# A change to a kernel

A Trainium2 kernel in Tile for eight cores. Each change is traced through the code before it is run; then its result is given, and at the end why.

## The inputs

From the reference program:

~~~python
kernel_name = 'mk_cond_resid_d2_seqx_r4_c43050'
~~~

The reference program's inputs, by name, type and shape, before any split over the cores:

~~~text
x: bfloat16 [64, 64, 256]
cond_1024: bfloat16 [64, 256]
L0_cond_W_q: bfloat16 [256, 256]
L0_cond_b_q: bfloat16 [256]
L0_cond_W_kv: bfloat16 [256, 512]
L0_cond_b_kv: bfloat16 [512]
L0_cond_no_op_k: bfloat16 [1, 16, 1, 16]
L0_cond_no_op_v: bfloat16 [1, 16, 1, 16]
L0_cond_W_proj: bfloat16 [256, 256]
L0_cond_b_proj: bfloat16 [256]
L1_cond_W_z: bfloat16 [256, 256]
L1_cond_U_z: bfloat16 [256, 256]
L1_cond_C_z: bfloat16 [256, 256]
L1_cond_b_z: bfloat16 [256]
L1_cond_W_r: bfloat16 [256, 256]
L1_cond_U_r: bfloat16 [256, 256]
L1_cond_C_r: bfloat16 [256, 256]
L1_cond_b_r: bfloat16 [256]
L1_cond_W: bfloat16 [256, 256]
L1_cond_U: bfloat16 [256, 256]
L1_cond_C: bfloat16 [256, 256]
L1_cond_b: bfloat16 [256]
~~~

## The kernel

This version passes the check below.

~~~python
import ml_dtypes
import numpy as np
from concourse import mybir
BF = mybir.dt.bfloat16
F32 = mybir.dt.float32
ALU = mybir.AluOpType
ACTF = mybir.ActivationFunctionType
ET = mybir.EngineType
T = 64
NB = 8
CH = 16
NCH = T // CH
BIG = -1.0e30
SHIPS = [(0, 16), (16, 32), (32, 48), (48, 56), (56, 60), (60, 63), (63, 64)]
SEM_OF = [0, 0, 0, 1, 2, 3, 4]
SUBS = [(0, 8), (8, 16), (16, 32), (32, 48), (48, 64)]
BEGINS = [2, 7, 16, 32]
def input_shard_spec():
    eight = ("core_a", "core_b", "hbm")
    return {"x": (eight, None, None), "cond_1024": (eight, None)}
def constants():
    p = np.arange(128)[:, None]
    b = np.arange(8)[None, :]
    head = (p // 16 == b).astype(float)
    one = (p == b).astype(float)
    big = np.where((p < NB) & (p != b), BIG, 0.0)
    sv = (p == 1) * 1.0 - (p == 2)
    neg = (p == 0) * -1.0
    v0 = (p == 2) * 1.0
    pad = np.zeros((128, 5))
    return np.concatenate([head, one, big, sv, neg, v0, pad], 1).astype(ml_dtypes.bfloat16)
def kernel(tc, ins, outs):
    nc = tc.nc
    with (
        tc.sbuf_pool(name="w", bufs=1) as wp,
        tc.psum_pool(name="ps", bufs=1) as pp,
    ):
        body(tc, nc, ins, outs[0], wp, pp)
def body(tc, nc, ins, out, wp, pp):
    act, dve, pe, pool, sp = nc.scalar, nc.vector, nc.tensor, nc.gpsimd, nc.sync
    def sb(name, shape, dt=BF):
        return wp.tile(shape, dt, name=name, tag=name)
    def bank(name):
        return pp.tile([128, 512], F32, name=name, tag=name)
    RB = [bank(f"rb{m}") for m in range(2)]
    HB = [bank(f"hb{m}") for m in range(2)]
    ZB = [bank(f"zb{i}") for i in range(2)]
    actp, scr = bank("actp"), bank("scr")
    cst_d = nc.inline_tensor(constants(), name="gru_constants")
    cst = sb("cst", [128, 32])
    hmask, one8, am8 = cst[:, 0:8], cst[:, 8:16], cst[:, 16:24]
    c_sv, c_neg, c_v0, c_e0 = cst[:, 24:25], cst[:, 25:26], cst[:, 26:27], cst[:, 8:9]
    ones, ident = sb("ones", [128, 128]), sb("ident", [128, 128])
    amask = sb("amask", [128, NB, 16])
    condp = sb("condp", [128, 256])
    condT = sb("condT", [128, 2, NB])
    xrow = [sb(f"xrow{c}", [128, 256]) for c in range(NCH)]
    wk, wv = sb("wk", [128, 2, 256]), sb("wv", [128, 2, 256])
    wq, wpj = sb("wq", [128, 2, 256]), sb("wpj", [128, 2, 256])
    W = {g: sb(f"W{g}", [128, 2, 256]) for g in "zrh"}
    C = {g: sb(f"C{g}", [128, 2, 256]) for g in "zrh"}
    U = {g: sb(f"U{g}", [128, 2, 256]) for g in "zrh"}
    ra, rk, rq, rp = (sb(n, [128, 256]) for n in ("ra", "rk", "rq", "rp"))
    rg = {g: sb(f"rg{g}", [128, 256]) for g in "zrh"}
    v0c = sb("v0c", [128, 2])
    bqc, cvec = sb("bqc", [128, 2], F32), sb("cvec", [128, 2], F32)
    vT = {g: sb(f"vT{g}", [128, 2, NB]) for g in "zrh"}
    bd = [[sb(f"bd{s}{m}", [128, NB, 16]) for m in range(2)] for s in range(2)]
    xT = [sb(f"xT{c}", [128, 2, 128]) for c in range(NCH)]
    qT = [sb(f"qT{c}", [128, 2, 128]) for c in range(NCH)]
    wm = [sb(f"wm{c}", [128, 128]) for c in range(NCH)]
    x1T = [sb(f"x1T{c}", [128, 2, 128]) for c in range(NCH)]
    P = [sb(f"P{m}", [128, 128]) for m in range(2)]
    k2 = lambda ap: ap.rearrange("(k p) n -> p k n", p=128)
    row = lambda ap: ap.unsqueeze(0)
    hw = lambda ap: ap.rearrange("a h b d -> (a h b d)")
    flat = lambda t: t[:].rearrange("p b h -> p (b h)")
    tb = lambda ap: ap.rearrange("p (t b) -> p t b", b=NB)
    names = {"z": "_z", "r": "_r", "h": ""}
    def loadx(eng, c):
        eng.dma_start(out=xrow[c][:, :],
                      in_=ins["x"][:, c * CH:(c + 1) * CH, :].rearrange("b t d -> t b d"))
    def mm(o, l, r, start=False):
        pe.matmul(o, l, r, start=start, stop=False, skip_group_check=True)
    def half(w, k, m):
        return w[:, k, m * 128:(m + 1) * 128]
    def rhalf(r, m):
        return r[:, m * 128:(m + 1) * 128]
    def steps(col, n):
        return col.unsqueeze(1).to_broadcast([128, n, NB])
    region = tc.manual_schedule(engines={ET.PE, ET.Activation, ET.DVE, ET.SP, ET.Pool})
    region.__enter__()
    dve.memset(ra[:], 0.0)
    dve.memset(condp[:], 0.0)
    dve.memset(rq[:], 0.0)
    act.preload_act_table(ACTF.Sigmoid)
    sp.dma_start(out=wv[:], in_=k2(ins["L0_cond_W_kv"][:, 256:512]))
    act.dma_start(out=cst[:], in_=cst_d[:, :])
    sp.dma_start(out=condp[0:NB, :], in_=ins["cond_1024"][:, :])
    sp.dma_start(out=wq[:], in_=k2(ins["L0_cond_W_q"]))
    sp.dma_start(out=rq[0:1, :], in_=row(ins["L0_cond_b_q"][:]))
    sp.dma_start(out=wk[:], in_=k2(ins["L0_cond_W_kv"][:, 0:256]))
    sp.dma_start(out=wpj[:], in_=k2(ins["L0_cond_W_proj"]))
    for g in "zhr":
        sp.dma_start(out=C[g][:], in_=k2(ins["L1_cond_C" + names[g]]))
        sp.dma_start(out=W[g][:], in_=k2(ins["L1_cond_W" + names[g]]))
    for g in "rhz":
        sp.dma_start(out=U[g][:], in_=k2(ins["L1_cond_U" + names[g]]))
    for c in range(1, NCH):
        loadx(sp, c)
    dve.memset(rk[:], 0.0)
    dve.memset(ones[:], 1.0)
    for s in (1, 0):
        for m in range(2):
            dve.memset(bd[s][m][:], 0.0)
    dve.memset(rp[:], 0.0)
    for g in "zhr":
        dve.memset(rg[g][:], 0.0)
    loadx(pool, 0)
    pool.dma_start(out=ra[0:2, :], in_=ins["L0_cond_b_kv"][:].rearrange("(a n) -> a n", a=2))
    pool.dma_start(out=ra[2:3, :], in_=row(hw(ins["L0_cond_no_op_v"])))
    pool.dma_start(out=rk[0:1, :], in_=row(hw(ins["L0_cond_no_op_k"])))
    pool.affine_select(ident[:], ones[:], [[-1, 128]], ALU.is_equal, 0.0, base=0, channel_multiplier=1)
    pool.dma_start(out=rp[0:1, :], in_=row(ins["L0_cond_b_proj"][:]))
    for g in "zhr":
        pool.dma_start(out=rg[g][0:1, :], in_=row(ins["L1_cond_b" + names[g]][:]))
    act.copy(amask[:], am8.unsqueeze(2).to_broadcast([128, NB, 16]))
    N0 = SUBS[0][1] * NB
    lo, hi = slice(0, N0), slice(N0, 128)
    T0 = SUBS[0][1]
    km = lambda ap: ap.rearrange("p (m b) -> p m b", m=2)
    def kv(s, o):
        for m in range(2):
            for k in range(2):
                mm(o[:, m, :], half((wk, wv)[s], k, m), condT[:, k, :], start=(m == 0 and k == 0))
            extra = ((ra, c_e0), (rk, c_neg)) if s == 0 else ((ra, c_sv),)
            for r, col in extra:
                mm(o[:, m, :], rhalf(r, m), col.to_broadcast([128, NB]))
    def block_diag(s, o):
        for m in range(2):
            dve.tensor_tensor(bd[s][m][:, :, 8 * m:8 * m + 8],
                              o[:, m].unsqueeze(2).to_broadcast([128, NB, 8]),
                              hmask.unsqueeze(1).to_broadcast([128, NB, 8]), ALU.mult)
    def cond_part(g, o):
        for m in range(2):
            for k in range(2):
                mm(o[:, m, :], half(C[g], k, m), condT[:, k, :], start=(m == 0 and k == 0))
            mm(o[:, m, :], rhalf(rg[g], m), c_e0.to_broadcast([128, NB]))
    def proj_out(g, m, c):
        t0, t1 = SUBS[c]
        if g == "z":
            v = ZB[t0 // 32][:].rearrange("p (t m b) -> p t m b", m=2, b=NB)
            return v[:, t0 % 32:t0 % 32 + t1 - t0, m, :]
        return tb((RB if g == "r" else HB)[m][:, t0 * NB:t1 * NB])
    def cols(c):
        t0, t1 = SUBS[c]
        return t0 // CH, slice((t0 % CH) * NB, (t0 % CH + t1 - t0) * NB)
    def direct_c(g):
        for m in range(2):
            o = proj_out(g, m, 0)
            for k in range(2):
                mm(o, half(C[g], k, m), steps(condT[:, k, :], T0), start=(k == 0 and not (g == "z" and m)))
    def direct_b(g):
        for m in range(2):
            mm(proj_out(g, m, 0), rhalf(rg[g], m), steps(c_e0.to_broadcast([128, NB]), T0))
    ctp = km(scr[:, 0:16])
    for k in range(2):
        mm(ctp[:, k, :], rhalf(condp, k), one8, start=(k == 0))
    dve.tensor_copy(condT[:], ctp)
    xtp = actp[:, 0:128].bitcast(BF).rearrange("p (k n) -> p k n", k=2)
    for k in range(2):
        pe.transpose(xtp[:, k, :], rhalf(xrow[0], k), ident[:])
    act.copy(xT[0][:, :, lo], xtp[:, :, lo])
    act.copy(xT[0][:, :, hi], xtp[:, :, hi])
    kvp = [km(RB[1][:, 0:16]), km(RB[0][:, 0:16])]
    kv(1, kvp[1])
    block_diag(1, kvp[1])
    qb = [ZB[0][:, 0:N0], ZB[1][:, 0:N0]]
    for m in range(2):
        for k in range(2):
            mm(qb[m], half(wq, k, m), xT[0][:, k, lo], start=(k == 0))
        mm(qb[m], rhalf(rq, m), c_e0.to_broadcast([128, N0]))
    act.copy(qT[0][:, 0, lo], qb[0])
    dve.tensor_copy(qT[0][:, 1, lo], qb[1])
    kv(0, kvp[0])
    block_diag(0, kvp[0])
    for m in range(2):
        mm(scr[:, 16 + m:17 + m], rhalf(ra, m), c_v0)
    dve.tensor_copy(v0c[:], scr[:, 16:18])
    Pp = [HB[m][:, 0:128] for m in range(2)]
    for m in range(2):
        for k in range(2):
            mm(Pp[m], flat(bd[1][k]), half(wpj, k, m), start=(k == 0))
    act.copy(P[0][:], Pp[0])
    dve.tensor_copy(P[1][:], Pp[1])
    dps = scr[:, 64:64 + N0]
    mm(tb(dps), flat(amask), steps(one8, T0), start=True)
    for k in range(2):
        mm(dps, flat(bd[0][k]), qT[0][:, k, lo])
    act.activation(wm[0][:, lo], dps, ACTF.Sigmoid)
    cp = RB[0][:, 32:34]
    for m in range(2):
        for k in range(2):
            mm(cp[:, m:m + 1], half(wpj, k, m), v0c[:, k:k + 1])
        mm(cp[:, m:m + 1], rhalf(rp, m), c_e0)
    dve.tensor_copy(cvec[:], cp)
    direct_c("z")
    ob = [RB[1][:, 128:128 + N0], ZB[1][:, 128:128 + N0]]
    mm(ob[1], ident[:], xT[0][:, 1, lo], start=True)
    mm(ob[0], P[0][:], wm[0][:, lo], start=True)
    mm(ob[1], P[1][:], wm[0][:, lo])
    dve.scalar_tensor_tensor(x1T[0][:, 0, lo], ob[0], cvec[:, 0:1], xT[0][:, 0, lo],
                             ALU.add, ALU.add)
    act.activation(x1T[0][:, 1, lo], ob[1], ACTF.Identity, bias=cvec[:, 1:2])
    def proj_v(g, m, c, start=False):
        mm(proj_out(g, m, c), ident[:], steps(vT[g][:, m, :], SUBS[c][1] - SUBS[c][0]), start=start)
    def proj_w(g, m, c, ks=(0, 1), start=False):
        i, cs = cols(c)
        for k in ks:
            mm(proj_out(g, m, c), half(W[g], k, m), tb(x1T[i][:, k, cs]), start=start and k == 0)
    direct_b("z")
    direct_c("h")
    direct_b("h")
    for g in "zh":
        for m in range(2):
            proj_w(g, m, 0)
    direct_c("r")
    def sub_tasks(c):
        ci, cs = cols(c)
        n = cs.stop - cs.start
        nt = n // NB
        def area(m):
            return scr[:, 128 * m:128 * m + n]
        pt = scr[:, 0:128].bitcast(BF).rearrange("p (k n) -> p k n", k=2)
        def T_pe():
            for k in range(2):
                pe.transpose(pt[:, k, :], rhalf(xrow[ci], k), ident[:])
        def T_dve():
            dve.tensor_copy(xT[ci][:], pt)
        def q_pe():
            for m in range(2):
                for k in range(2):
                    mm(area(m), half(wq, k, m), xT[ci][:, k, cs], start=(k == 0 and m == 0))
        def q_act():
            for m in range(2):
                act.activation(qT[ci][:, m, cs], area(m), ACTF.Identity, bias=bqc[:, m:m + 1])
        def d_pe():
            mm(tb(area(0)), flat(amask), steps(one8, nt), start=True)
            for k in range(2):
                mm(area(0), flat(bd[0][k]), qT[ci][:, k, cs])
        def d_act():
            act.activation(wm[ci][:, cs], area(0), ACTF.Sigmoid)
        def o_pe():
            mm(area(0), P[0][:], wm[ci][:, cs], start=True)
            mm(area(1), P[1][:], wm[ci][:, cs])
            mm(area(1), ident[:], xT[ci][:, 1, cs])
        def o_dve():
            dve.scalar_tensor_tensor(x1T[ci][:, 0, cs], area(0), cvec[:, 0:1], xT[ci][:, 0, cs],
                                     ALU.add, ALU.add)
        def o_act():
            act.activation(x1T[ci][:, 1, cs], area(1), ACTF.Identity, bias=cvec[:, 1:2])
        def v_pe(g):
            def f():
                for m in range(2):
                    proj_v(g, m, c, start=(g == "z" and m == 0 and SUBS[c][0] == 32))
            return f
        def w_pe(g, *ms, v=False):
            def f():
                for m in ms:
                    if v:
                        proj_v(g, m, c)
                    proj_w(g, m, c)
            return f
        tasks = [(q_pe, None, q_act, v_pe("z")), (d_pe, None, d_act, v_pe("r")), (o_pe, o_dve, o_act, None)]
        if n <= 64:
            return tasks + [(w_pe("h", 0, 1, v=True), None, None, w_pe("z", 0, 1)),
                            (None, None, None, w_pe("r", 0, 1))]
        return [(T_pe, T_dve, None, None)] + tasks + [
            (w_pe("h", 0, v=True), None, None, w_pe("z", 0)),
            (w_pe("h", 1, v=True), None, None, w_pe("z", 1)),
            (None, None, None, w_pe("r", 0)), (None, None, None, w_pe("r", 1))]
    def cond_tasks():
        vp = {g: km(scr[:, 16 * i:16 * i + 16]) for i, g in enumerate("zhr")}
        bqp = scr[:, 64:66]
        def zh_pe():
            for g in "zh":
                cond_part(g, vp[g])
        def zh_dve():
            for g in "zh":
                dve.tensor_copy(vT[g][:], vp[g])
        def r_all():
            cond_part("r", vp["r"])
            for m in range(2):
                mm(bqp[:, m:m + 1], rhalf(rq, m), c_e0)
            act.copy(vT["r"][:], vp["r"])
            act.copy(bqc[:], bqp)
        return [(zh_pe, zh_dve, None, r_all)]
    hT = sb("hT", [128, T, 16], F32)
    last = len(SHIPS) - 1
    yT = sb("yT", [128, 2, T * NB])
    ship_of = [next(i for i, (a, b) in enumerate(SHIPS) if a <= t < b) for t in range(T)]
    yrow = [sb(f"yrow{i}", [128, 256]) for i in range(last + 1)]
    small = [b - a <= 4 for a, b in SHIPS]
    every = [sb(f"every{i}", [8, 8, b - a, 256] if small[i] else [64, b - a, 256])[:]
             for i, (a, b) in enumerate(SHIPS)]
    zt = [sb(f"zt{i}", [128, 16], F32) for i in range(2)]
    bt = [sb(f"bt{i}", [128, 16]) for i in range(2)]
    at = [sb(f"at{i}", [128, 16]) for i in range(2)]
    rh = [sb(f"rh{i}", [128, 16]) for i in range(2)]
    rs, hs = sb("rs", [128, 8], F32), sb("hs", [128, 8], F32)
    ya, yb = sb("ya", [128, 2, 128]), sb("yb", [128, 2, 128])
    for y in (yT, ya, yb):
        pool.memset(y[:], 0.0)
    ract = [actp[:, 0:8], rs[:]]
    hact = [actp[:, 8:16], hs[:]]
    def zv(t):
        return ZB[t // 32][:, (t % 32) * 16:(t % 32 + 1) * 16]
    def rv(B, t, m):
        return B[m][:, t * 8:(t + 1) * 8]
    H2 = [slice(0, 8), slice(8, 16)]
    yp = [RB[m][:, 0:128] for m in range(2)]
    def rec(g, t, v, ks=(0, 1)):
        for k in ks:
            for m in range(2):
                o = zv(t)[:, H2[m]] if g == "z" else rv(RB if g == "r" else HB, t, m)
                mm(o, half(U[g], k, m), v[:, H2[k]])
    def ycols(t):
        a, b = SHIPS[ship_of[t]]
        cols = slice(a * NB, b * NB)
        tile = yT[:, :, cols]
        if ship_of[t] == last:
            tile = (yb if t == T - 1 else ya)[:, :, 128 - (b - a) * NB:128]
        return tile.rearrange("p m (b t) -> p m b t", b=NB)[:, :, :, t - a]
    def y_task(i):
        a, b = SHIPS[i]
        pt = scr[:, 0:128].bitcast(BF).rearrange("p (m n) -> p m n", m=2)
        w0 = b * NB - 128
        rows = slice((a * NB - w0) // 32 * 32, 128)
        def f():
            for m in range(2):
                pe.transpose(pt[:, m, :], yT[:, m, w0:w0 + 128], ident[:])
        def g():
            act.copy(yrow[i][rows, :].rearrange("p (m n) -> p m n", m=2), pt[rows])
        return (f, None, g, None)
    with tc.collective(replica_groups=[list(range(8))], shared_outs=every,
                       sems=SEM_OF[-1] + 1) as cc:
        def ship(i):
            a, b = SHIPS[i]
            n = b - a
            src = yrow[i][128 - n * NB:128, :]
            to = "b R" if small[i] else "(R b)"
            sem = SEM_OF[i]
            incs.setdefault(sem, []).append((i, cc.remote_dma_broadcast_einops(
                every[i], src, remote_sem=cc.sems[sem],
                repeat=f"R (b t) f -> S {to} t f", sizes={"b": NB})))
            if SEM_OF[i:i + 2] == [sem, sem]:
                return
            got = [j for j, _ in incs[sem]]
            cc.wait_inc(cc.sems[sem], sum(inc for _, inc in incs[sem]), acquire=[every[j] for j in got])
            for j in got:
                t0, t1 = SHIPS[j]
                if small[j]:
                    sp.dma_start(out=out[:, t0:t1, :].rearrange("(r b) t d -> b r (t d)", b=NB),
                                 in_=every[j].rearrange("b r t d -> b r (t d)"))
                    continue
                cuts = [t0, t0 + 6, t0 + 11, t1] if t1 - t0 == 16 else [t0, t1]
                for u0, u1 in zip(cuts, cuts[1:]):
                    sp.dma_start(out=out[:, u0:u1, :], in_=every[j][:, u0 - t0:u1 - t0, :])
        incs = {}
        bg, pending = [], []
        for t in range(T):
            i, j = t % 2, (t + 1) % 2
            if t == 1:
                bg = cond_tasks()
            for c, begin in enumerate(BEGINS, 1):
                if t == begin:
                    bg = bg + sub_tasks(c)
            for s, (a, b) in enumerate(SHIPS[:-1]):
                if t == min(b + 1, T - 1):
                    f, _, g, _ = y_task(s)
                    bg = [(None, None, None, lambda: (f(), g())) if t == b else (f, None, g, None)] + bg
                    pending.append(s)
            task = bg.pop(0) if bg else (None,) * 4
            hp = hT[:, t - 1, :] if t else None
            if t:
                rec("r", t, bt[j], (0,))
                rec("r", t, bt[j], (1,))
                for m in range(2):
                    act.activation(ract[m], rv(RB, t, m), ACTF.Sigmoid)
                rec("z", t, bt[j])
            act.activation(zt[i][:], zv(t), ACTF.Sigmoid)
            if task[0]:
                task[0]()
            if t:
                for m in range(2):
                    dve.tensor_tensor(rh[i][:, H2[m]], ract[m], hp[:, H2[m]], ALU.mult)
                dve.scalar_tensor_tensor(at[i][:], zt[i][:], 1.0, hp, ALU.subtract, ALU.mult,
                                         reverse0=True)
            if task[1]:
                task[1]()
            if t:
                rec("h", t, rh[i], (0,))
                rec("h", t, rh[i], (1,))
            for m in range(2):
                act.activation(hact[m], rv(HB, t, m), ACTF.Tanh)
            if task[2]:
                task[2]()
            if t == 0:
                for m in range(2):
                    proj_w("r", m, 0)
                direct_b("r")
            if t and t + 1 < T:
                rec("r", t + 1, at[i])
                rec("z", t + 1, at[i])
            if task[3]:
                task[3]()
            c, s = divmod(t, CH)
            x1 = x1T[c][:, :, s * NB:(s + 1) * NB]
            v2 = lambda ap: ap.rearrange("p (m b) -> p m b", m=2)
            if t == T - 1:
                ya_last = ya[:, :, 128 - (T - SHIPS[-1][0]) * NB:128].rearrange(
                    "p m (b t) -> p m b t", b=NB)[:, :, :, T - 1 - SHIPS[-1][0]]
                dve.tensor_tensor(ya_last, v2(at[i][:]), x1, ALU.add)
                for m in range(2):
                    mm(yp[m], ya[:, m, :], ident[:], start=True)
            for m in range(2):
                dve.tensor_tensor(ycols(t)[:, m] if t == T - 1 else bt[i][:, H2[m]],
                                  hact[m], zt[i][:, H2[m]], ALU.mult)
            if t < T - 1:
                if t:
                    dve.tensor_tensor(hT[:, t, :], bt[i][:], at[i][:], ALU.add)
                else:
                    dve.tensor_copy(hT[:, t, :], bt[i][:])
                pool.tensor_tensor(ycols(t), v2(hT[:, t, :]), x1, ALU.add)
            for s in pending:
                ship(s)
            pending.clear()
        assert not bg
        for m in range(2):
            mm(yp[m], yb[:, m, :], ident[:])
        for m, copy in enumerate((dve.tensor_copy, act.copy)):
            copy(yrow[last][96:128, m * 128:(m + 1) * 128], yp[m][96:128, :])
        ship(last)
    region.__exit__(None, None, None)
~~~

## The check

Each version is built for the chip and then run in the instruction-level simulator with its race detector on. The run must end, and the outputs must be finite and agree with the reference within bounds. A version can fail by a data race, a semaphore race, a deadlock, NaN or inf, wrong values, a read of memory that it has not written, or a refusal by the build. The simulator fills memory that was never written with NaN and refuses most reads of bytes that still belong to an earlier tile. Tile gives a tile its slot at its first write; tiles of one tag take their slots in the order in which the code first writes them, while other ready work may be reordered; a deadlock over slots is found when the kernel is built. The race detector takes semaphore waits and drains, with what follows from them, as order. Queue order serves between TensorE's matmuls and transposes, except in the row-tile case below; on another engine it does not order a compute instruction's write after an earlier compute instruction's read, whatever the distance. It also counts as data races, when nothing orders them, two engines on one PSUM bank and 32-partition quadrant, reads included; two matmuls from different row tiles of one tiling mode into one bank and quadrant; and two Pool instructions in which different Q7 cores both read or both write the same 16 partitions, the cores being counted from each operand's start partition. A wait on an engine's compute instruction covers its earlier compute instructions. Most reads of SBUF or PSUM bytes last written under another tensor's name are refused, padding included.

## Change 1, to the kernel above

~~~diff
--- before.py
+++ after.py
@@ -1,5 +1,3 @@
-import ml_dtypes
-import numpy as np
 from concourse import mybir
 BF = mybir.dt.bfloat16
 F32 = mybir.dt.float32
@@ -10,25 +8,14 @@
 NB = 8
 CH = 16
 NCH = T // CH
-BIG = -1.0e30
+BIG = -2.0 ** 100
 SHIPS = [(0, 16), (16, 32), (32, 48), (48, 56), (56, 60), (60, 63), (63, 64)]
 SEM_OF = [0, 0, 0, 1, 2, 3, 4]
 SUBS = [(0, 8), (8, 16), (16, 32), (32, 48), (48, 64)]
-BEGINS = [2, 7, 16, 32]
+BEGINS = [3, 8, 16, 32]
 def input_shard_spec():
     eight = ("core_a", "core_b", "hbm")
     return {"x": (eight, None, None), "cond_1024": (eight, None)}
-def constants():
-    p = np.arange(128)[:, None]
-    b = np.arange(8)[None, :]
-    head = (p // 16 == b).astype(float)
-    one = (p == b).astype(float)
-    big = np.where((p < NB) & (p != b), BIG, 0.0)
-    sv = (p == 1) * 1.0 - (p == 2)
-    neg = (p == 0) * -1.0
-    v0 = (p == 2) * 1.0
-    pad = np.zeros((128, 5))
-    return np.concatenate([head, one, big, sv, neg, v0, pad], 1).astype(ml_dtypes.bfloat16)
 def kernel(tc, ins, outs):
     nc = tc.nc
     with (
@@ -46,12 +33,12 @@
     HB = [bank(f"hb{m}") for m in range(2)]
     ZB = [bank(f"zb{i}") for i in range(2)]
     actp, scr = bank("actp"), bank("scr")
-    cst_d = nc.inline_tensor(constants(), name="gru_constants")
-    cst = sb("cst", [128, 32])
-    hmask, one8, am8 = cst[:, 0:8], cst[:, 8:16], cst[:, 16:24]
-    c_sv, c_neg, c_v0, c_e0 = cst[:, 24:25], cst[:, 25:26], cst[:, 26:27], cst[:, 8:9]
     ones, ident = sb("ones", [128, 128]), sb("ident", [128, 128])
+    one8, c_e0, c_v0 = ident[:, 0:8], ident[:, 0:1], ident[:, 2:3]
+    hmask = sb("hmask", [128, 8], F32)
     amask = sb("amask", [128, NB, 16])
+    pick = sb("pick", [128, 2])
+    c_sv, c_neg = pick[:, 0:1], pick[:, 1:2]
     condp = sb("condp", [128, 256])
     condT = sb("condT", [128, 2, NB])
     xrow = [sb(f"xrow{c}", [128, 256]) for c in range(NCH)]
@@ -90,15 +77,15 @@
         return col.unsqueeze(1).to_broadcast([128, n, NB])
     region = tc.manual_schedule(engines={ET.PE, ET.Activation, ET.DVE, ET.SP, ET.Pool})
     region.__enter__()
+    dve.memset(ones[:], 1.0)
+    pool.affine_select(ident[:], ones[:], [[-1, 128]], ALU.is_equal, 0.0, base=0, channel_multiplier=1)
+    dve.memset(condp[:], 0.0)
     dve.memset(ra[:], 0.0)
-    dve.memset(condp[:], 0.0)
-    dve.memset(rq[:], 0.0)
     act.preload_act_table(ACTF.Sigmoid)
     sp.dma_start(out=wv[:], in_=k2(ins["L0_cond_W_kv"][:, 256:512]))
-    act.dma_start(out=cst[:], in_=cst_d[:, :])
+    loadx(act, 0)
     sp.dma_start(out=condp[0:NB, :], in_=ins["cond_1024"][:, :])
     sp.dma_start(out=wq[:], in_=k2(ins["L0_cond_W_q"]))
-    sp.dma_start(out=rq[0:1, :], in_=row(ins["L0_cond_b_q"][:]))
     sp.dma_start(out=wk[:], in_=k2(ins["L0_cond_W_kv"][:, 0:256]))
     sp.dma_start(out=wpj[:], in_=k2(ins["L0_cond_W_proj"]))
     for g in "zhr":
@@ -109,22 +96,27 @@
     for c in range(1, NCH):
         loadx(sp, c)
     dve.memset(rk[:], 0.0)
-    dve.memset(ones[:], 1.0)
-    for s in (1, 0):
-        for m in range(2):
-            dve.memset(bd[s][m][:], 0.0)
+    dve.memset(rq[:], 0.0)
     dve.memset(rp[:], 0.0)
     for g in "zhr":
         dve.memset(rg[g][:], 0.0)
-    loadx(pool, 0)
+    dve.memset(amask[:], 0.0)
+    dve.memset(amask[0:NB], BIG)
+    dve.scalar_tensor_tensor(amask[:], one8.unsqueeze(2).to_broadcast([128, NB, 16]), -BIG, amask[:],
+                             ALU.mult, ALU.add)
+    dve.tensor_tensor(c_sv, ident[:, 1:2], c_v0, ALU.subtract)
+    dve.tensor_scalar(c_neg, c_e0, -1.0, None, ALU.mult)
+    dve.tensor_reduce(hmask[:], ident[:].rearrange("p (h d) -> p h d", h=8), mybir.AxisListType.X, ALU.add)
+    for s in (1, 0):
+        for m in range(2):
+            dve.memset(bd[s][m][:], 0.0)
     pool.dma_start(out=ra[0:2, :], in_=ins["L0_cond_b_kv"][:].rearrange("(a n) -> a n", a=2))
     pool.dma_start(out=ra[2:3, :], in_=row(hw(ins["L0_cond_no_op_v"])))
     pool.dma_start(out=rk[0:1, :], in_=row(hw(ins["L0_cond_no_op_k"])))
-    pool.affine_select(ident[:], ones[:], [[-1, 128]], ALU.is_equal, 0.0, base=0, channel_multiplier=1)
+    pool.dma_start(out=rq[0:1, :], in_=row(ins["L0_cond_b_q"][:]))
     pool.dma_start(out=rp[0:1, :], in_=row(ins["L0_cond_b_proj"][:]))
     for g in "zhr":
         pool.dma_start(out=rg[g][0:1, :], in_=row(ins["L1_cond_b" + names[g]][:]))
-    act.copy(amask[:], am8.unsqueeze(2).to_broadcast([128, NB, 16]))
     N0 = SUBS[0][1] * NB
     lo, hi = slice(0, N0), slice(N0, 128)
     T0 = SUBS[0][1]
@@ -179,11 +171,12 @@
     for m in range(2):
         for k in range(2):
             mm(qb[m], half(wq, k, m), xT[0][:, k, lo], start=(k == 0))
+    kv(0, kvp[0])
+    block_diag(0, kvp[0])
+    for m in range(2):
         mm(qb[m], rhalf(rq, m), c_e0.to_broadcast([128, N0]))
     act.copy(qT[0][:, 0, lo], qb[0])
     dve.tensor_copy(qT[0][:, 1, lo], qb[1])
-    kv(0, kvp[0])
-    block_diag(0, kvp[0])
     for m in range(2):
         mm(scr[:, 16 + m:17 + m], rhalf(ra, m), c_v0)
     dve.tensor_copy(v0c[:], scr[:, 16:18])
@@ -280,21 +273,20 @@
             (w_pe("h", 1, v=True), None, None, w_pe("z", 1)),
             (None, None, None, w_pe("r", 0)), (None, None, None, w_pe("r", 1))]
     def cond_tasks():
-        vp = {g: km(scr[:, 16 * i:16 * i + 16]) for i, g in enumerate("zhr")}
-        bqp = scr[:, 64:66]
-        def zh_pe():
-            for g in "zh":
+        vp = {g: km(scr[:, 256 + 16 * i:272 + 16 * i]) for i, g in enumerate("zhr")}
+        bqp = scr[:, 320:322]
+        def zr_pe():
+            for g in "zr":
                 cond_part(g, vp[g])
-        def zh_dve():
-            for g in "zh":
-                dve.tensor_copy(vT[g][:], vp[g])
-        def r_all():
-            cond_part("r", vp["r"])
             for m in range(2):
                 mm(bqp[:, m:m + 1], rhalf(rq, m), c_e0)
+        def zr_act():
+            act.copy(vT["z"][:], vp["z"])
             act.copy(vT["r"][:], vp["r"])
             act.copy(bqc[:], bqp)
-        return [(zh_pe, zh_dve, None, r_all)]
+        def h_dve():
+            dve.tensor_copy(vT["h"][:], vp["h"])
+        return [(zr_pe, None, zr_act, lambda: cond_part("h", vp["h"])), (None, h_dve, None, None)]
     hT = sb("hT", [128, T, 16], F32)
     last = len(SHIPS) - 1
     yT = sb("yT", [128, 2, T * NB])
@@ -370,11 +362,14 @@
         bg, pending = [], []
         for t in range(T):
             i, j = t % 2, (t + 1) % 2
-            if t == 1:
+            if t == 2:
                 bg = cond_tasks()
             for c, begin in enumerate(BEGINS, 1):
                 if t == begin:
-                    bg = bg + sub_tasks(c)
+                    new = sub_tasks(c)
+                    if bg:
+                        new[0] = (new[0][0], bg.pop()[1], *new[0][2:])
+                    bg = bg + new
             for s, (a, b) in enumerate(SHIPS[:-1]):
                 if t == min(b + 1, T - 1):
                     f, _, g, _ = y_task(s)
@@ -387,13 +382,16 @@
                 rec("r", t, bt[j], (1,))
                 for m in range(2):
                     act.activation(ract[m], rv(RB, t, m), ACTF.Sigmoid)
-                rec("z", t, bt[j])
-            act.activation(zt[i][:], zv(t), ACTF.Sigmoid)
+                if t > 1:
+                    rec("z", t, bt[j])
+            if t != 1:
+                act.activation(zt[i][:], zv(t), ACTF.Sigmoid)
             if task[0]:
                 task[0]()
             if t:
                 for m in range(2):
                     dve.tensor_tensor(rh[i][:, H2[m]], ract[m], hp[:, H2[m]], ALU.mult)
+            if t > 1:
                 dve.scalar_tensor_tensor(at[i][:], zt[i][:], 1.0, hp, ALU.subtract, ALU.mult,
                                          reverse0=True)
             if task[1]:
@@ -401,8 +399,14 @@
             if t:
                 rec("h", t, rh[i], (0,))
                 rec("h", t, rh[i], (1,))
+            if t == 1:
+                rec("z", t, bt[j])
             for m in range(2):
                 act.activation(hact[m], rv(HB, t, m), ACTF.Tanh)
+            if t == 1:
+                act.activation(zt[i][:], zv(t), ACTF.Sigmoid)
+                dve.scalar_tensor_tensor(at[i][:], zt[i][:], 1.0, hp, ALU.subtract, ALU.mult,
+                                         reverse0=True)
             if task[2]:
                 task[2]()
             if t == 0:
~~~

### Trace

1. The hunks in order.
- Imports of numpy and ml_dtypes go, and `BIG` becomes `-2.0 ** 100`. `BEGINS` becomes `[3, 8, 16, 32]`, and `constants()` goes.
- `cst` goes. `one8`, `c_e0` and `c_v0` become slices of `ident`; new tiles are `hmask` (F32), `pick` and its slices.
- `ones` and `ident` are made first. x chunk 0 loads from the ACT queue, and the `rq` row loads from Pool.
- DVE builds `amask`, `c_sv`, `c_neg`, `hmask`.
- `kv(0)` and `block_diag(0)` move before the q bias matmuls.
- `cond_tasks` uses `scr` columns 256-303 and 320-321, in two tasks.
- The loop starts those at t=2, merges the second with `sub_tasks(1)`, and at t=1 delays z.

2. Constants. `ident[p,c]` is 1 where p equals c, so `one8` is p==b, `c_e0` is p==0 and `c_v0` is p==2, as in the old table. `ident[:, 1:2]` minus `c_v0` gives +1 at partition 1 and -1 at 2, the old sv. `c_neg` is -1 at partition 0. `hmask` sums `ident[p, 16h:16h+16]`, which is 1 exactly when p//16 is h. Its output is F32 and its input bf16, so no low-precision accumulation arises. No remaining line uses `np`, `ml_dtypes` or `cst`.

3. `amask`. The first memset writes 0 everywhere, and the second writes -2^100 on partitions 0-7. The `scalar_tensor_tensor` adds `one8 * 2^100`. On p==b below 8 the result is -2^100 + 2^100 = 0, exact because powers of two fit bf16. Other entries of partitions 0-7 stay at -2^100, and partitions from 8 up get 0. Could the in-place form hurt? Input and output share one element order and one full pattern, so each element is read before its own write. Both SBUF inputs start at partition 0, so the two-quadrant hazard does not apply. The mask stays finite, and `Sigmoid` of about -1.27e30 is 0 as it was of -1e30.

4. Who writes `ident` before its readers? `dve.memset(ones[:], 1.0)` leads DVE, and `pool.affine_select(ident[:]...` leads Pool. The DVE reads of `ident` come later in the code, and PE first reads it in `ctp`. DVE waits for Pool, and Pool waits only for the first DVE memset: no cycle. Tile generates the semaphores from tracked tile accesses, same-engine read-after-write included.

5. Row loads. `dve.memset(rq[:], 0.0)` now precedes `pool.dma_start(out=rq[0:1, :]`. The memsets of `ra`, `rk`, `rp` and `rg` also precede their DMAs. `loadx(act, 0)` fills all 128 partitions of `xrow[0]` with a plain copy; the Trainium skill's DMA page allows plain DMAs from ACT. No cast is involved beyond what the SP loads of the same tensor do, and those are HWDGE too.

6. The q hunk. `qb[0]` is in `ZB[0]` and `qb[1]` in `ZB[1]`, each started at k=0. `kv(0, kvp[0])` writes `RB[1][:, 0:16]` with a start. Does that start clear the open q groups' bits? The skill's PSUM page limits the clearing to the output's own 2 KiB bank, so `ZB` bits survive and the delayed bias matmuls add. DVE now does `block_diag(0)` before copying `qb[1]`; `bd[0]` was zeroed earlier. PE does not need the q copy until `dps`, so nothing cycles.

7. `cp` in `RB[0][:, 32:34]` has no start. Its bits were cleared by `kv(1)` in `RB[0]`, and `kv(0)` lies in the other bank, so the first `cp` matmul of each column overwrites and the rest add.

8. The loop at t=0 and t=1. At t=0 `zt[0]`, `bt[0]` and `hT[0]` are made. At t=1 `bg` is empty. The order is rec r with `bt[0]`, both r sigmoids, `rh[1]`, rec h, rec z with `bt[0]`, tanh, then `zt[1]`, then `at[1]`. Is `zt[1]` or `at[1]` read before it is written? `rec("r", t + 1, at[i])` and the `hact * zt` product both follow in the code, so no. `if t > 1` skips the early z and at, and each is done exactly once.

9. At t=2 the popped task is `(zr_pe, None, zr_act, cond_part h)`. Group z writes columns 256-271 after a bank-wide clear. Group r, at 288-303, clears again, but z is complete by then and only bits go. `bqp` at 320-321 has no start: are its bits clear? r's start cleared the whole bank and r set only its own columns, so both columns are overwritten. `zr_act` copies z, r and `bqp`, and only then does h (272-287) start.

10. At t=3 `bg` holds `(None, h_dve, None, None)`. The new first entry becomes `(q_pe, h_dve, q_act, v_pe z)`, and `bg.pop()` leaves nothing behind. `q_pe` writes `scr` 0-63 and 128-191 and clears the bank's bits before `h_dve` reads 272-287. Is h lost? No: the skill states that only bits are cleared and unwritten bytes keep readable data. The write ranges miss 272-287.

11. Collisions at t=3: PE writes `scr`, DVE reads h and ACT reads q, all in one bank. All three go through the single tile `scr`, and Tile serializes any same-bank pair of engines within a tensor, reads included. A circular wait? PE's `q_pe` precedes both readers in code and needs neither. DVE reaches `h_dve` after `rh` and `at` of t=3, which depend only on earlier work. It closes.

12. First use of the copies. `bqc` is read by `q_act` at t=3, written at t=2. `vT["z"]` is read at t=3 in `task[3]`, `vT["r"]` at t=4, and `vT["h"]` at t=6. Every write is earlier.

13. Deadlines. `sub_tasks(1)` has five tasks, t=3 to 7, so all gates of columns 8-15 are done in `task[3]` of t=7. Step t=8 reads them next. `bg` is empty at t=8, so no merge happens. `sub_tasks(2)` has eight tasks, t=8 to 15, and its last, `w_pe("r", 1)`, is at t=15 `task[3]`, before the t=16 sigmoids. The earlier `rec("r", 16, at)` merely becomes the first writer of its column on clear bits, and the later projection adds.

14. x1 for the Pool sums: t=8 needs the o task at t=5; t=16 needs the o task at t=11. At t=16 `bg` is empty again, and the eight tasks plus the y task of t=17 end at t=24. From t=32 eight tasks plus one end at t=40. The later y tasks are untouched, so `assert not bg` holds as before. The merge branch fires only at t=3.

15. Semaphores of the collective, ships and tail are unaltered. SBUF loses `cst` and gains `hmask` and `pick`, a negligible change.

16. Remaining doubt: the positional forms of `tensor_reduce` and `tensor_scalar` are builder signatures not settled by printed lines, though both read naturally. The riskiest access is `h_dve` reading `scr` after `q_pe` restarts the bank, closed by the bits-only clear and by disjoint columns in one tracked tile. The forecast is a pass.

Verdict before the run: it passes the check (chance of passing: 85 in 100).

### Result

The version passed the check.

## Why change 1 passed

A near version read memory that it had not written, or went out of bounds:

~~~text
concourse.bass_interp.WorkerFailure: Worker process crashed during simulation: 1 (exit code 1), 3 (exit code 1), 4 (exit code 1), 5 (exit code 1), 6 (exit code 1), 7 (exit code 1), 8 (exit code 1)
Worker 1 raised RuntimeError: Attempt to read data for sbuf tensor ident_109 (id: 7) accessed memory that's uninitialized
(The other workers' errors are in this exception's `raised`, and on stderr.)
~~~

From that version to this one:

~~~diff
--- before.py
+++ after.py
@@ -79,4 +79,5 @@
     region.__enter__()
     dve.memset(ones[:], 1.0)
+    pool.affine_select(ident[:], ones[:], [[-1, 128]], ALU.is_equal, 0.0, base=0, channel_multiplier=1)
     dve.memset(condp[:], 0.0)
     dve.memset(ra[:], 0.0)
@@ -110,5 +111,4 @@
         for m in range(2):
             dve.memset(bd[s][m][:], 0.0)
-    pool.affine_select(ident[:], ones[:], [[-1, 128]], ALU.is_equal, 0.0, base=0, channel_multiplier=1)
     pool.dma_start(out=ra[0:2, :], in_=ins["L0_cond_b_kv"][:].rearrange("(a n) -> a n", a=2))
     pool.dma_start(out=ra[2:3, :], in_=row(hw(ins["L0_cond_no_op_v"])))
@@ -274,6 +274,6 @@
             (None, None, None, w_pe("r", 0)), (None, None, None, w_pe("r", 1))]
     def cond_tasks():
-        vp = {g: km(scr[:, 16 * i:16 * i + 16]) for i, g in enumerate("zhr")}
-        bqp = scr[:, 64:66]
+        vp = {g: km(scr[:, 256 + 16 * i:272 + 16 * i]) for i, g in enumerate("zhr")}
+        bqp = scr[:, 320:322]
         def zr_pe():
             for g in "zr":
~~~

The place most likely to break is the new dependence of DVE and PE on `ident`. Once `cst` is gone, `one8`, `c_e0` and `c_v0` are slices of `ident`, and DVE reads `ident` to build `amask`, `c_sv`, `c_neg` and `hmask`.

In the passing version `pool.affine_select(ident[:], ones[:], ...)` stands directly after `dve.memset(ones[:], 1.0)`, ahead of all of those reads, so Tile records each as a read after that write and makes it wait.

The near version had the same `affine_select` after the `bd` memsets, hence after the DVE lines that read `ident`. Tile tracks dependencies in the order the code is written, so those reads had no earlier write to wait for. The message names the tensor, `ident_109`, and says the memory is uninitialized; the reader is likely the `amask` `scalar_tensor_tensor`, the first to use `one8`. The rule that memory must be written before it is read comes from the check and the message.

In the kernel before the change the late `affine_select` was harmless: masks and selectors came from `cst`, and `ident` was first read by the PE transposes further down.

The trace in hindsight. The forecast was right. Step 4 decided it: it asked who writes `ident` before its readers and closed on `pool.affine_select` now preceding every DVE and PE read, the very line the near version had too late. Step 16 ranked `h_dve` after `q_pe` as the riskiest access, while the near run failed on `ident`. The near version also kept the condition groups in the low `scr` columns, h at 16-31, which `q_pe` at t=3 would overwrite before `h_dve` reads them. The third hunk removes that separate fault, which the message does not report.

One sentence of step 13 is false, without effect on the verdict: `rec("r", 16, at)` at t=15 is not the first writer of its column. The d task of `sub_tasks(2)` runs at t=10 and its `v_pe("r")` has already written the r columns from t=16 on, so the recurrence adds to them.

The pass settles the doubt of step 16 about the positional forms of `tensor_reduce` and `tensor_scalar`, which was a guess on unprinted signatures, and the `amask` arithmetic of step 3 in the simulator.

To carry over. When a loaded constant table is replaced by slices of a tile computed on chip, check that the instruction writing that tile stands in the code ahead of every new reader, not only ahead of its old ones.
